# A change to a kernel

A Trainium2 kernel in raw Bass. Each change is traced through the code before it is run; then its result is given, and at the end why.

## The inputs

From the reference program:

~~~python
kernel_name = 'mk_macaron_d1_jaxref_r4_8cde1e'
~~~

The reference program's inputs, by name, type and shape:

~~~text
L0_attn_x: float32 [2, 2048, 256]
L0_attn_in_proj_w: float32 [1024, 256]
L0_attn_conv_w: float32 [512, 4]
L0_attn_conv_b: float32 [512]
L0_attn_x_proj_w: float32 [96, 512]
L0_attn_dt_proj_w: float32 [512, 64]
L0_attn_dt_proj_b: float32 [512]
L0_attn_A_log: float32 [512, 16]
L0_attn_D: float32 [512]
L0_attn_out_proj_w: float32 [256, 512]
L0_attn_c_fc_w: float32 [512, 256]
L0_attn_c_proj_w: float32 [256, 512]
L0_ffn_gate_w: float32 [8, 256]
L0_ffn_gate_b: float32 [8]
L0_ffn_W1: float32 [8, 256, 1024]
L0_ffn_b1: float32 [8, 1024]
L0_ffn_W2: float32 [8, 1024, 256]
L0_ffn_b2: float32 [8, 256]
~~~

## The kernel

This version passes the check below. Parts that the changes do not touch are left out, as marked.

~~~python
import math
import concourse.bass as bass
from concourse import mybir
from contextlib import ExitStack
FP32 = mybir.dt.float32
FP32R = mybir.dt.float32r
BF16 = mybir.dt.bfloat16
U32 = mybir.dt.uint32
ALU = mybir.AluOpType
ACT = mybir.ActivationFunctionType
AX = mybir.AxisListType
P = 128
TOKENS, D = 4096, 256
BATCH = 2
TT = TOKENS // P
DK = D // P
EXPERTS, FF, TOPK = 8, 1024, 2
CAP = 640
ROWS_E = TOPK * CAP
BLOCKS = EXPERTS * ROWS_E // P
CH = 256
CPE = ROWS_E // CH
CHT = CH // P
NCHUNK = EXPERTS * CPE
FK = FF // P
FP = FK // 2
DROPPED = 20000
LN_EPS = 1e-5
RMS_EPS = 1.1920928955078125e-07
DI, DS, DC, DR = 512, 16, 4, 64
EK = DI // P
CT = 512
CTT = CT // P
MCH = TOKENS // CT
XPR = DR + 2 * DS
W_IN, W_XP = 0, DK * 2 * DI
W_DT = W_XP + EK * XPR
W_OUT = W_DT + DI
W_FC = W_OUT + EK * D
W_PJ = W_FC + DK * 2 * D
W_ALL = W_PJ + EK * D
C_CW, C_CB, C_DB, C_D, C_AL, C_ALL = 0, 4, 5, 6, 7, 7 + DS
def sem_maker(nc, C, tag):
    def get(name, own=False):
        full = f"{tag}_{name}" if own else f"{tag[0]}_{name}"
        if full not in C["sems"]:
            C["sems"][full] = C["whole"].enter_context(nc.semaphore(full))
        return C["sems"][full]
    return get
def buf_maker(nc, ctx, tag):
    return lambda name, shape, dt=FP32: ctx.enter_context(nc.sbuf_tensor(f"{tag}_{name}", shape, dt))
def chain(eng, sem, before=0):
    count = [0]
    def link(instruction):
        count[0] += 1
        instruction.then_inc(sem, 1)
        eng.wait_ge(sem, before + count[0])
    return link
def route(nc, tag, X, C, PS, R, raw, W1, W2, xrows, sums, x_dram):
    ctx = ExitStack()
    with ctx:
        sem, sb = sem_maker(nc, C, tag), buf_maker(nc, ctx, tag)
# ... lines 63 to 65 left out
        NX = 4
# ... lines 67 to 94 left out
        GT, NH = 4, 4
# ... lines 96 to 114 left out
        QUARTERS, HALVES = 4, 2
        Q = TT // QUARTERS
# ... lines 117 to 122 left out
            def store(h):
                for g in range(NX):
                    sp.wait_ge(xn_ok, h * NX + (g + 1))
                    sp.dma_start(xrows[bass.ds(h * (NX * 4 * P) + g * 4 * P, 4 * P), 0:D].rearrange("(t p) d -> p t d", p=P),
                                 xn[:, g, :, :]).then_inc(xn_out[g], 16)
# ... lines 128 to 149 left out
        def _(dve):
            V = nc.vector
# ... lines 152 to 161 left out
            def normed(out, t):
                return V.tensor_scalar(out, X[:, bass.ds(t, 1), :].rearrange("p o d -> p (o d)"),
                                       mean[:, bass.ds(t, 1)], rstd[:, bass.ds(t, 1)], ALU.subtract, ALU.mult)
            def statistics(q):
# ... lines 166 to 169 left out
                LINKS = 6
# ... lines 171 to 182 left out
            def norm(h, quarter):
                dve.wait_ge(rstd_ok, h * 2 + (quarter + 1))
                for g in (2 * quarter, 2 * quarter + 1):
                    dve.wait_ge(xn_free, h * NX + (g + 1))
                    dve.wait_ge(tp_ok, h * NX + (g + 1))
                    for a in range(4):
                        last = normed(xn[:, g, a, :], h * (2 * Q) + (g * 4 + a))
                    last.then_inc(xn_ok, 1)
# ... lines 191 to 271 left out
        def _(gp):
            G = nc.gpsimd
# ... lines 274 to 295 left out
        def _(act):
            with act.Fori(0, HALVES, 1) as h:
                for pair in range(0, NX, 2):
                    for g in range(2):
                        act.wait_ge(tp_ok, h * NX + (pair + g + 1 + TP0))
                        nc.scalar.activation(xnT[:, g, :, :], PS[:, 2 * g:2 * g + 2, :], ACT.Copy).then_inc(xnT_ok, 1)
                    for g in range(2):
                        act.wait_ge(lgp_ok, h * NX + (pair + g + 1))
                        nc.scalar.activation(lg[:, bass.ds(h * (NX * 4) + (pair + g) * 4, 4), :],
                                             PS[:, 4 + g, 0:4 * EXPERTS].rearrange("p (t e) -> p t e", e=EXPERTS),
                                             ACT.Copy).then_inc(lg_ok, 1)
            act.wait_ge(sh_ok, 1)
            nc.scalar.activation(lg[:, :, :], lg[:, :, :], ACT.Exp).then_inc(ex_ok, 1)
            with act.Fori(0, TT // (NH * GT), 1) as i:
                for g in range(NH):
# ... lines 311 to 313 left out
                    act.wait_ge(abs_ok, i * (2 * NH) + (2 * g + 1))
                    nc.scalar.activation(one, one, ACT.Relu, scale=-1.0, bias=1.0).then_inc(abs_ok, 1)
                    act.wait_ge(abs_ok, i * (2 * NH) + (2 * g + 2))
                    nc.scalar.activation(inblock[:, g, :, :, 1, :].rearrange("p c a s -> p (c a) s"), one, ACT.Copy,
                                         scale=part_no[:, :]).then_inc(block_ok, 1)
        @block.tensor
        def _(pe):
# ... lines 321 to 359 left out
def load_quarter(sp, W1, W2, raw, e, q):
    if q < 2:
        return sp.dma_start(raw[:, q, :], W1[bass.ds(e, 1), q * P:(q + 1) * P, :].rearrange("o p f -> p (o f)"))
    src = W2[bass.ds(e, 1), (q - 2) * 4 * P:(q - 1) * 4 * P, :].rearrange("o (j p) d -> p (o j) d", p=P)
    return sp.dma_start(raw[:, q, :].rearrange("p (j d) -> p j d", d=D), src)
def experts(nc, tag, C, PS, R, raw, xrows, sums, W1, W2, b2):
    ctx = ExitStack()
    with ctx:
        sem, sb = sem_maker(nc, C, tag), buf_maker(nc, ctx, tag)
# ... lines 369 to 394 left out
        TURN = 2 * CPE
        Y0, YB0, YF0 = 1, 2, CPE
        BEHIND = 3
        LANDED = 16 * CHT
        def chunks(eng, step):
            with eng.Fori(0, EXPERTS // 2 - 1, 1) as i:
                for c in range(TURN):
                    step(i, c, False)
            for c in range(TURN):
                step(EXPERTS // 2 - 1, c, True)
        def rows_of(eng, i, e2):
            return eng.value_load(R["rows"][0:1, bass.ds(i * 2 + e2, 1)], min_val=0, max_val=ROWS_E)
        def if_taken(eng, rows, c, work, signal):
            j = c % CPE
            if j < 2:
                return work()
            eng.sem_inc(passed, 1)
            with eng.If(rows > j * CH):
                work()
            with eng.Else():
                for s, so_far, n in signal:
                    eng.wait_ge(s, so_far)
                    eng.sem_inc(s, n)
        @block.sync
        def _(sp):
            def load_w(e, q):
                load_quarter(sp, W1, W2, raw, e, q).then_inc(wraw[q], 16)
            sp.dma_start(b2_all[:, :, :].rearrange("p e d -> p (e d)"), b2.to_broadcast([P, EXPERTS * D])).then_inc(b2_in, 16)
            def step(i, c, last):
                e2, j = divmod(c, CPE)
                if j < 4 and not (last and e2 == 1):
                    sp.wait_ge(wl_ok, i * 8 + (4 * e2 + j + 1))
                    load_w(i * 2 + (e2 + 1), j)
            chunks(sp, step)
        @block.gpsimd
        def _(gp):
            G = nc.gpsimd
            last_token = gp.to_reg(TOKENS - 1)
            def indices(i, c, buffer, table, done):
                e = c // CPE
                G.tensor_copy(buffer[:, e % 2, :], R[table][:, bass.ds(i * (TURN * CHT) + c * CHT, CPE * CHT)]).then_inc(done, 1)
                gp.wait_ge(done, i * 2 + (e + 1))
                gp.sem_inc(carried, 1)
            def column(buffer, c, t):
                at = (c % CPE) * CHT + t
                return bass.IndirectOffsetOnAxis(ap=buffer[:, (c // CPE) % 2, at:at + 1], axis=0)
            def gather(i, c):
                if c % CPE == 0:
                    indices(i, c, gix, "token", gx_ok)
                for t in range(CHT):
                    G.indirect_dma_start(out=xin[:, c % CPE, t, :], out_offset=None, in_=xrows, in_offset=column(gix, c, t),
                                         bounds_check=last_token, oob_is_err=False).then_inc(xin_ok[c % CPE], 16)
            def scatter(i, c):
                for t in range(CHT):
                    G.indirect_dma_start(out=sums, out_offset=column(six, c, t), in_=ysb[:, c % CPE, t, :], in_offset=None,
                                         compute_op=ALU.add, bounds_check=last_token, oob_is_err=False).then_inc(stored[c % CPE], 16)
            def settled(i, c):
                gp.wait_ge(stored[c % CPE], i * (2 * LANDED) + LANDED * (c // CPE + 1))
                gp.sem_inc(ysb_free, 1)
# ... lines 454 to 478 left out
        def _(pe):
            M = nc.tensor.matmul
            pe.sem_inc(y_ok, Y0)
            def turn(i, c, first=False):
                pe.wait_ge(xin_ok[c % CPE], i * (2 * LANDED) + LANDED * (c // CPE + 1))
                if not first:
                    pe.wait_ge(xl_ok, i * TURN + c)
                for k in range(DK):
                    for t in range(CHT):
                        last = nc.tensor.transpose(PS[:, B_XT, k * CH + t * P:k * CH + (t + 1) * P],
                                                   xin[:, c % CPE, t, k * P:(k + 1) * P], C["ident"][:, :])
                last.then_inc(xT_ok, 1)
            rows = [None]
            def up(i, c, first=False):
                e2, j = divmod(c, CPE)
                w = e2 % 2
                if j == 0:
                    pe.wait_ge(wl_ok, i * 8 + (4 * e2 + 2))
                pe.wait_ge(xl_ok, i * TURN + (c + 1))
                if_taken(pe, rows[0], c, lambda: up_products(i, c, w, first), [(s1_ok, i * (TURN * FP) + c * FP, FP)])
            def up_products(i, c, w, first):
                for pair in range(FP):
                    if not first:
                        pe.wait_ge(u_ok, i * (TURN * FP) + ((c - 1) * FP + pair + 1))
                    for m in range(2):
                        f = slice((2 * pair + m) * P, (2 * pair + m + 1) * P)
                        terms = [(wx[:, w, k, f], rx[:, c % 2, k, :]) for k in range(DK)
                                 for wx, rx in ((wh, xh), (wh, xl), (wl, xh))]
                        for n, (a, r) in enumerate(terms):
                            last = M(PS[:, B_S1 + pair, m * CH:(m + 1) * CH], a, r, start=(n == 0), stop=(n == len(terms) - 1))
                    last.then_inc(s1_ok, 1)
            def down(i, c):
                e2, j = divmod(c, CPE)
                w = e2 % 2
                if j == 0:
                    pe.wait_ge(wl_ok, i * 8 + (4 * e2 + 4))
                pe.wait_ge(hl_ok, i * (TURN * FP) + (c + 1) * FP)
                pe.wait_ge(yb_ok, i * TURN + (c - 1 + YB0))
                if_taken(pe, rows[0], c, lambda: down_products(c, w), [(y_ok, i * TURN + (c + Y0), 1)])
            def down_products(c, w):
                for t in range(CHT):
                    ts = slice(t * P, (t + 1) * P)
                    terms = [(hx[:, c % 2, f, ts], wx[:, w, 2 + f // 4, (f % 4) * D:(f % 4 + 1) * D])
                             for f in range(FK) for hx, wx in ((hh, wh), (hl, wh), (hh, wl))]
                    for n, (a, r) in enumerate(terms):
                        last = M(PS[:, B_Y + c % 2, t * D:(t + 1) * D], a, r, start=(n == 0), stop=(n == len(terms) - 1))
                last.then_inc(y_ok, 1)
# ... lines 526 to 528 left out
            def step(i, c, last):
                if c % CPE == 0:
                    rows[0] = rows_of(pe, i, c // CPE)
                if not (last and c + 2 >= TURN):
                    turn(*((i, c + 2) if c + 2 < TURN else (i + 1, c + 2 - TURN)))
                if not (last and c + 1 >= TURN):
                    up(*((i, c + 1) if c + 1 < TURN else (i + 1, c + 1 - TURN)))
                down(i, c)
            chunks(pe, step)
        @block.scalar
        def _(act):
            A = nc.scalar.activation
            def split_w(e2, i, q):
                act.wait_ge(wraw[q], i * 32 + 16 * (e2 + 1))
                A(wh[:, e2 % 2, q, :], raw[:, q, :], ACT.Copy).then_inc(wh_ok, 1)
            def rows(i, c):
                act.wait_ge(xT_ok, i * TURN + (c + 1))
                A(xh[:, c % 2, :, :].rearrange("p k c -> p (k c)"), PS[:, B_XT, :], ACT.Copy).then_inc(xh_ok, 1)
            taken = [None]
            def hidden(i, c):
                if_taken(act, taken[0], c, lambda: high(i, c), [(hh_ok, i * (TURN * FP) + c * FP, FP)])
            def high(i, c):
                for pair in range(FP):
                    act.wait_ge(u_ok, i * (TURN * FP) + (c * FP + pair + 1))
                    A(hh[:, c % 2, 2 * pair:2 * pair + 2, :], u[:, pair, :, :], ACT.Relu).then_inc(hh_ok, 1)
# ... lines 554 to 558 left out
            def step(i, c, last):
                e2, j = divmod(c, CPE)
                if j == 0:
                    taken[0] = rows_of(act, i, e2)
                if not (last and c + 2 >= TURN):
                    act.wait_ge(s1_ok, i * (TURN * FP) + (c + 1) * FP)
                    rows(*((i, c + 2) if c + 2 < TURN else (i + 1, c + 2 - TURN)))
                act.wait_ge(y_ok, i * TURN + (c + Y0))
                if not (last and c + 1 >= TURN):
                    hidden(*((i, c + 1) if c + 1 < TURN else (i + 1, c + 1 - TURN)))
                if j >= 1 and not (last and e2 == 1):
                    split_w(*((1, i) if e2 == 0 else (0, i + 1)), j - 1)
            chunks(act, step)
        @block.vector
        def _(dve):
            V = nc.vector
            dve.sem_inc(yb_ok, YB0)
            dve.sem_inc(ysb_free, YF0)
            def split_w(e2, i, q):
                dve.wait_ge(wh_ok, i * 8 + (4 * e2 + q + 1))
                V.tensor_tensor(wl[:, e2 % 2, q, :], raw[:, q, :], wh[:, e2 % 2, q, :].bitcast(FP32), ALU.subtract).then_inc(wl_ok, 1)
            def rows(i, c):
                dve.wait_ge(xh_ok, i * TURN + (c + 1))
                V.tensor_tensor(xl[:, c % 2, :, :].rearrange("p k c -> p (k c)"), PS[:, B_XT, :],
                                xh[:, c % 2, :, :].rearrange("p k c -> p (k c)").bitcast(FP32), ALU.subtract).then_inc(xl_ok, 1)
                if not (isinstance(i, int) and i == 0 and c == 0):
                    dve.wait_ge(picked, i * TURN + c)
                V.tensor_tensor(both_w[:, :, :], xin[:, c % CPE, :, D:D + TOPK],
                                R["pick"][:, bass.ds(i * (TURN * CHT) + c * CHT, CHT), :], ALU.mult).then_inc(part_w, 1)
                dve.wait_ge(part_w, i * TURN + (c + 1))
                V.tensor_tensor(wv[:, c % CPE, :], both_w[:, :, 0], both_w[:, :, 1], ALU.add).then_inc(picked, 1)
            taken = [None]
            def hidden(i, c):
                if_taken(dve, taken[0], c, lambda: bias_and_low(i, c),
                         [(u_ok, i * (TURN * FP) + c * FP, FP), (hl_ok, i * (TURN * FP) + c * FP, FP)])
            def bias_and_low(i, c):
                e2 = c // CPE
                def bias(pair):
                    dve.wait_ge(s1_ok, i * (TURN * FP) + (c * FP + pair + 1))
                    b1 = C["b1"][:, bass.ds(i * (2 * FK) + (e2 * FK + 2 * pair), 2)]
                    V.tensor_tensor(u[:, pair, :, :], PS[:, B_S1 + pair, :].rearrange("p (m c) -> p m c", m=2),
                                    b1.unsqueeze(2).to_broadcast([P, 2, CH]), ALU.add).then_inc(u_ok, 1)
                def low(pair):
                    dve.wait_ge(hh_ok, i * (TURN * FP) + (c * FP + pair + 1))
                    V.scalar_tensor_tensor(hl[:, c % 2, 2 * pair:2 * pair + 2, :], u[:, pair, :, :], 0.0,
                                           hh[:, c % 2, 2 * pair:2 * pair + 2, :].bitcast(FP32), ALU.max, ALU.subtract).then_inc(hl_ok, 1)
                bias(0)
                for pair in range(1, FP):
# ... lines 607 to 609 left out
            def out(i, c):
                e2 = c // CPE
                dve.wait_ge(y_ok, i * TURN + (c + 1 + Y0))
                dve.wait_ge(ysb_free, i * TURN + (c + 1))
                b2 = b2_all[:, bass.ds(i * 2 + e2, 1), :].rearrange("p o d -> p (o d)")
                V.tensor_tensor(ysb[:, c % CPE, :, :], PS[:, B_Y + c % 2, :].rearrange("p (t d) -> p t d", t=CHT),
                                b2.unsqueeze(1).to_broadcast([P, CHT, D]), ALU.add).then_inc(yb_ok, 1)
                dve.wait_ge(yb_ok, i * TURN + (c + 1 + YB0))
                for t in range(CHT):
                    y = ysb[:, c % CPE, t, :]
                    last = V.tensor_scalar(y, y, wv[:, c % CPE, t:t + 1], None, ALU.mult)
                last.then_inc(yw_ok, 1)
# ... lines 622 to 627 left out
            def step(i, c, last):
# ... lines 629 to 631 left out
                if not (last and c + 2 >= TURN):
                    dve.wait_ge(s1_ok, i * (TURN * FP) + (c + 1) * FP)
                    rows(*((i, c + 2) if c + 2 < TURN else (i + 1, c + 2 - TURN)))
                dve.wait_ge(y_ok, i * TURN + (c + Y0))
                if not (last and c + 1 >= TURN):
                    hidden(*((i, c + 1) if c + 1 < TURN else (i + 1, c + 1 - TURN)))
                out(i, c)
                if j >= 1 and not (last and e2 == 1):
                    split_w(*((1, i) if e2 == 0 else (0, i + 1)), j - 1)
            chunks(dve, step)
def mamba(nc, X, C, PS, sums, mamba_w, mamba_c, bc_dram):
    ctx = ExitStack()
    with ctx:
        sem, sb = sem_maker(nc, C, "m"), buf_maker(nc, ctx, "m")
        MW = sb("MW", [P, W_ALL])
        mc = sb("mc", [P, EK, C_ALL])
        A = sb("A", [P, EK, DS])
        skip = sb("skip", [P, EK, P])
        taps = sb("taps", [P, EK, DC, P])
        mask = sb("mask", [P, MCH + 1], U32)
        fmask = sb("fmask", [P, MCH + 1])
        st = sb("st", [P, 2 * CTT, 6])
        tk = sb("tk", [P, 5, TT])
        nmean, rstd, rrms, shift, rshift = (tk[:, n, :] for n in range(5))
        var = sb("var", [P, 2, 2 * CTT])
        mhalf = sb("mhalf", [P, 2, 2 * CTT])
        eps = sb("eps", [P, CTT])
        XI = sb("XI", [P, EK, DC - 1 + CT])
        U = sb("U", [P, 2, EK, CT])
        TH = sb("TH", [P, 6, CT])
        T3 = TH[:, 0:EK, :]
        def hid(e, n=1):
            at = e + 4 if e < 2 else e
            return TH[:, at:at + n, :]
        xrT = sb("xrT", [P, DK, CT])
        hT = sb("hT", [P, DK, CT])
        XR = sb("XR", [P, CTT, D])
        XP = sb("XP", [P, CTT, D])
        ssq = sb("ssq", [P, CTT])
        SZ = sb("SZ", [P, 2, CTT, DI])
        YT = sb("YT", [P, 2, CT])
        DT = sb("DT", [P, EK, CT])
        DTU = sb("DTU", [P, EK, CT])
        dB = sb("dB", [P, 2, 2, CT])
        NG = 4
        G = sb("G", [P, NG, 2, CT])
        HS = sb("HS", [P, CT])
        ST = sb("ST", [P, DS, EK])
        NBC = 4
        BC = sb("BC", [P, NBC, 2, CT])
        sp1 = sb("sp1", [P, 2, CT])
        XD = sb("XD", [P, CT])
        w_in, mc_in, dch, a_raw, a_ok, diag_ok = (sem(n) for n in ("w_in", "mc_in", "dch", "a_raw", "a_ok", "diag_ok"))
        var_ok, pow_ok, stat_ok, w_in2 = (sem(n) for n in ("var_ok", "pow_ok", "stat_ok", "w_in2"))
        CALLS = [(0, 1), (1, 1)] + [(n, 2) for n in range(2, MCH, 2)]
        landed, stat_ch = [sem(f"landed{n}") for n in range(len(CALLS))], sem("stat_ch")
        f_w, f_r = sem("f_w"), sem("f_r")
        b_w, b_r = ([sem(f"{n}{b}") for b in range(2)] for n in ("b_w", "b_r"))
        xr_ok, tail_ok, u_ok, sz_ok, joined = sem("xr_ok"), sem("tail_ok"), sem("u_ok"), sem("sz_ok"), sem("joined")
        sp_exp, sp_ln, dt_ok, dtu_ok = (sem(n) for n in ("sp_exp", "sp_ln", "dt_ok", "dtu_ok"))
        bc_out = sem("bc_out")
        b_in, c_in = ([sem(f"{n}_in{b}") for b in range(NBC)] for n in "bc")
        dA_ok, dB_ok, scanned, g_ok, p_ok, g_read, kept, p_kept = (sem(n) for n in (
            "dA_ok", "dB_ok", "scanned", "g_ok", "p_ok", "g_read", "kept", "p_kept"))
        c_free = sem("c_free")
        yz_ok, xn_ok, sq_ok, v_ok, rs_ok, hr_ok, q_ok = (sem(n) for n in (
            "yz_ok", "xn_ok", "sq_ok", "v_ok", "rs_ok", "hr_ok", "q_ok"))
        block = ctx.enter_context(nc.Block())
        B_H, B_Y, AHEAD = 2, 6, 2
        PAIRS = EK // 2
        STEPS = PAIRS * DS
        def on_pool(n, j):
            return j == 1 and n % 4 == 1
        SHARED = STEPS // 4
        def product(n, j):
            kind = on_pool(n, j)
            order = [(m, i) for m in range(STEPS) for i in range(2) if on_pool(m, i) == kind]
            return p_ok if kind else g_ok, len(order), order.index((n, j)) + 1
        def wait_product(eng, k, n, j):
            signal, each, so_far = product(n % STEPS, j)
            eng.wait_ge(signal, k * each + (so_far if n >= 0 else so_far - each))
        def state(n, j):
            return PS[:, B_H + 2 * (n % AHEAD) + j, :]
        ON_PE, ON_ACT, ON_DVE, ON_POOL = range(4)
        _ = None
        LATE = {
            ("dt", 2): (0, 1, _, _), ("dt", 3): (3, 4, _, _), ("sp", 1): (_, 6, _, _), ("add", 1): (_, _, _, 10),
            ("du", 1): (_, _, _, 13), ("sz", 0): (_, 15, _, _), ("g", 0): (18, 19, _, _), ("g", 1): (18, 19, _, _),
            ("xn", 0): (_, 30, _, _),
        }
        EARLY = {
            ("xr", 0): (_, 2, _, _), ("T", 0): (4, 5, _, _), ("T", 1): (5, 6, _, _), ("x", 0): (7, 8, _, _), ("x", 1): (8, 9, _, _),
            ("c", 0): (9, 10, _, _), ("c", 1): (10, 11, _, _), ("x", 2): (11, 12, _, _), ("x", 3): (12, 13, _, _), ("c", 2): (13, 14, _, _),
            ("c", 3): (14, 15, _, _), ("silu", 0): (_, 15, _, _), ("z", 0): (17, 18, _, _), ("xp", 0): (19, 20, _, _),
            ("dt", 0): (21, 22, _, _), ("dt", 1): (22, 23, _, _), ("sp", 0): (_, 24, _, _), ("z", 1): (26, 27, _, _),
            ("add", 0): (_, _, _, 28), ("du", 0): (_, _, _, 30), ("z", 2): (29, 30, _, _), ("z", 3): (30, 31, _, _),
        }
        BACK = {
# ... lines 730 to 735 left out
        RING = sorted((use for table in (LATE, EARLY, BACK) for use in table if table[use][ON_PE] is not None),
                      key=lambda use: [table[use][ON_PE] for table in (LATE, EARLY, BACK) if use in table][0])
        BANK = {use: n % 2 for n, use in enumerate(RING)}
        def uses(turn, bank):
            late, early, back = turn not in ("end",), turn in ("first", "mid"), turn in ("mid", "last", "end")
            return [use for use in RING if BANK[use] == bank and (
                (late and use in LATE) or (early and use in EARLY) or (back and use in BACK))]
        def so_far(use, k):
            turn = k if use in LATE else k - 1 if use in EARLY else k + 1
            b = BANK[use]
            first, mid, last = (len(uses(t, b)) for t in ("first", "mid", "last"))
            if not isinstance(turn, int):
                return b, turn * mid + (first - mid) + uses("mid", b).index(use)
            kind = "first" if turn == 0 else "last" if turn == MCH - 1 else "end" if turn == MCH else "mid"
            base = 0 if turn == 0 else first + (min(turn, MCH - 1) - 1) * mid + (last if turn == MCH else 0)
            return b, base + uses(kind, b).index(use)
        F_FIRST, FIRST_BANK = {}, {}
# ... lines 753 to 757 left out
        FIRST = [("xr", 0)] + [use for use in F_FIRST if use[0] in "Txc"] + [
            ("xp", 0), ("dt", 0), ("dt", 1), ("sp", 0), ("add", 0), ("du", 0), ("z", 0), ("z", 1), ("z", 2), ("z", 3)]
        def in_first(use, k):
            return is_first(k) and use in F_FIRST
        def bank(use, k, rows=P):
            return PS[0:rows, FIRST_BANK[use] if in_first(use, k) else BANK[use], :]
        def wait_written(eng, use, k):
            if in_first(use, k):
                eng.wait_ge(f_w, F_FIRST[use] + 1)
            else:
                b, n = so_far(use, k)
                eng.wait_ge(b_w[b], n + 1)
        def wait_read(eng, k, *wanted, into=None):
            if in_first(wanted[0], k):
                eng.wait_ge(f_r, max(F_FIRST[use] for use in wanted) + 1)
                return
            for b in range(2):
                of_bank = [use for use in wanted if BANK[use] == b]
                if of_bank and not (into and BANK[into] == b):
                    eng.wait_ge(b_r[b], so_far(max(of_bank, key=RING.index), k)[1] + 1)
        def written(use, k):
            return f_w if in_first(use, k) else b_w[BANK[use]]
        def read(use, k):
            return f_r if in_first(use, k) else b_r[BANK[use]]
        SEND_AT = 26
        def run(eng, turn, front, back, last_yz):
            for p in FIRST:
                front(p, 0, 0)
            turn(0, 0, True, False)
            with eng.Fori(0, MCH // 2 - 1, 1) as i:
                turn(i * 2 + 1, 1, True, True)
                turn(i * 2 + 2, 0, True, True)
            turn(MCH - 1, 1, False, True)
            last_yz()
            for p in BACK:
                back(p, MCH - 1, 1)
        def items(engine, n, k, par, has_front, has_back, front, back):
            for p in LATE:
                if LATE[p][engine] == n:
                    front(p, k, par)
            for p in EARLY:
                if EARLY[p][engine] == n and has_front:
                    front(p, k + 1, 1 - par)
            for p in BACK:
                if BACK[p][engine] == n and has_back:
                    back(p, k - 1, 1 - par)
        def is_first(k):
            return isinstance(k, int) and k == 0
        def weights(at, width, tile, lo, n):
            return MW[:, at + tile * width + lo:at + tile * width + lo + n]
        @block.sync
        def _(sp):
            def load_sums(call):
                n, chunks = CALLS[call]
                sp.dma_start(X[:, n * CTT:(n + chunks) * CTT, :],
                             sums[n * CT:(n + chunks) * CT, :].rearrange("(t p) d -> p t d", p=P)).then_inc(landed[call], 16)
            load_sums(0)
            sp.dma_start(mc[:, :, :], mamba_c).then_inc(mc_in, 16)
# ... lines 816 to 820 left out
            def load(k, p, s):
                n = p * DS + s
                for j, landed in ((0, b_in), (1, c_in)):
                    if n >= NBC or not is_first(k):
                        if j == 0:
                            sp.wait_ge(dB_ok, k * STEPS + (n - NBC + 1))
                        else:
                            if on_pool((n - NBC) % STEPS, 1):
                                wait_product(sp, k, n - NBC, 1)
                                sp.sem_inc(c_free, 1)
                            wait_product(sp, k, n - NBC, 0 if on_pool((n - NBC) % STEPS, 1) else 1)
                    src = bc_dram[bass.ds(k, 1), j, s:s + 1, :].rearrange("o q t -> (o q) t")
                    sp.dma_start(BC[:, s % NBC, j, :], src.to_broadcast([P, CT])).then_inc(landed[s % NBC], 16)
            def send(k):
                wait_read(sp, k, ("xp", 0))
                sp.dma_start(bc_dram[bass.ds(k, 1), :, :, :].rearrange("o j s t -> (o j s) t"),
                             XD[DR:XPR, :]).then_inc(bc_out, 16)
            def front(p, k, par):
                if p == ("xp", 0):
                    send(k)
            def turn(k, par, has_front, has_back):
                sp.wait_ge(bc_out, k * 16 + 16)
                for p in range(PAIRS):
                    for s in range(DS):
                        load(k, p, s)
                        if p * DS + s == SEND_AT and has_front:
                            send(k + 1)
            run(sp, turn, front, lambda p, k, par: None, lambda: None)
        @block.tensor
        def _(pe):
            M = nc.tensor.matmul
            pe.wait_ge(w_in, 16)
            def wait_free(use, k):
                if in_first(use, k):
                    same = [m for other, m in F_FIRST.items() if FIRST_BANK[other] == FIRST_BANK[use] and m < F_FIRST[use]]
                    if same:
                        pe.wait_ge(f_r, max(same) + 1)
                    return
                b, n = so_far(use, k)
                if isinstance(n, int) and n == 0:
                    pe.wait_ge(f_r, len(F_FIRST))
                else:
                    pe.wait_ge(b_r[b], n)
            def gated_turned(p, k):
                e = p[1]
                pe.wait_ge(yz_ok, k * 2 + (e // 2 + 1))
                for a in range(CTT):
                    last = nc.tensor.transpose(bank(p, k)[:, a * P:(a + 1) * P], YT[:, e % 2, a * P:(a + 1) * P], C["ident"][:, :])
                return last
# ... lines 870 to 937 left out
            def turn(k, par, has_front, has_back):
                for p in range(PAIRS):
                    for s in range(DS):
                        n = p * DS + s
                        items(ON_PE, n, k, par, has_front, has_back, front, back)
                        if s == 0:
                            pe.wait_ge(u_ok, k + 1)
                            if is_first(k) and p == 0:
                                pe.wait_ge(f_r, len(F_FIRST))
                            else:
                                pe.wait_ge(yz_ok, k * 2 + p)
                            for j in range(2):
                                for a in range(CTT):
                                    ts = slice(a * P, (a + 1) * P)
                                    M(PS[:, B_Y + j, ts], U[:, par, 2 * p + j, ts], skip[:, 2 * p + j, :], start=(a == 0), stop=False)
                        for j in range(2):
                            wait_product(pe, k, n, j)
                            for a in range(CTT):
                                ts = slice(a * P, (a + 1) * P)
                                last = M(PS[:, B_Y + j, ts], G[:, n % NG, j, ts], C["ident"][:, :], is_transpose=True,
                                         start=False, stop=(s == DS - 1 and a == CTT - 1))
                        last.then_inc(g_read, 1)
            run(pe, turn, front, back, lambda: None)
        @block.scalar
        def _(act):
            def F(out, in_, func, **kw):
                return nc.scalar.activation(out, in_, func, **kw)
            def exp_set():
                act.preload_act_table_set("natural_log_exp_and_others")
# ... lines 967 to 969 left out
            def row(k, t):
                return X[:, bass.ds(k * CTT + t, 1), :].rearrange("p o d -> p (o d)")
            def col(a, k, t):
                return a[:, bass.ds(k * CTT + t, 1)]
            def front(p, k, par):
# ... lines 975 to 982 left out
                elif kind == "T":
                    F(xrT[:, n, :], bank(p, k), ACT.Copy).then_inc(read(p, k), 1)
                    if n == 1 and not is_first(k):
                        F(XI[:, :, 0:DC - 1], XI[:, :, CT:], ACT.Copy, scale=fmask[:, bass.ds(k, 1)]).then_inc(tail_ok, 1)
                elif kind == "x":
                    act.wait_ge(tail_ok, k + 1)
                    F(XI[:, n, DC - 1:], bank(p, k), ACT.Copy).then_inc(read(p, k), 1)
                elif kind == "c":
                    if not (isinstance(k, int) and k < 2):
                        act.wait_ge(dtu_ok, k * 2 - 2)
                        act.wait_ge(g_read, k * STEPS - (2 * STEPS - DS - 1))
                    F(U[:, par, n, :], bank(p, k), ACT.Silu if is_first(k) or n == EK - 1 else ACT.Identity,
                      bias=mc[:, n, C_CB:C_CB + 1]).then_inc(read(p, k), 1)
# ... lines 996 to 999 left out
                elif kind == "g":
                    F(T3[:, n, :], bank(p, k), ACT.Copy).then_inc(read(p, k), 1)
                elif kind == "z":
                    if not (isinstance(k, int) and k < 2):
                        act.wait_ge(yz_ok, k * 2 - 2)
                    F(SZ[:, par, n, :], bank(p, k), ACT.Copy).then_inc(read(p, k), 1)
                elif kind == "sz":
                    wait_read(act, k, *[("z", e) for e in range(EK)])
# ... lines 1008 to 1012 left out
                elif kind == "xp":
                    if not is_first(k):
                        act.wait_ge(bc_out, k * 16)
                    F(XD[0:XPR, :], bank(p, k, XPR), ACT.Copy).then_inc(read(p, k), 1)
                elif kind == "dt":
                    if n % 2 == 0:
# ... lines 1019 to 1025 left out
                elif kind == "sp":
                    wait_read(act, k, ("dt", 2 * n), ("dt", 2 * n + 1))
                    F(sp1[:, :, :], sp1[:, :, :], ACT.Exp, scale=-1.0).then_inc(sp_exp, 1)
                    act.wait_ge(sp_exp, k * 2 + (n + 1))
                    F(sp1[:, :, :], sp1[:, :, :], ACT.Ln, bias=1.0).then_inc(sp_ln, 1)
# ... lines 1031 to 1036 left out
            def back(p, k, par):
                kind, n = p
                if kind == "out":
                    wait_written(act, p, k)
                    F(XP[:, 2 * n:2 * n + 2, :].rearrange("p t d -> p (t d)"), bank(p, k), ACT.Copy).then_inc(read(p, k), 1)
                elif kind == "pj":
                    wait_written(act, p, k)
                    act.sem_inc(joined, 1)
                    x = X[:, bass.ds(k * CTT + 2 * n, 2), :]
                    F(x.rearrange("p t d -> p (t d)"), bank(p, k), ACT.Copy).then_inc(read(p, k), 1)
                elif kind == "sq":
                    wait_read(act, k, ("out", 0), ("out", 1))
                    for t in range(CTT):
                        last = F(XR[:, t, :], XP[:, t, :], ACT.Square, scale=1.0 / math.isqrt(D), accum_out=ssq[:, t:t + 1])
                    last.then_inc(sq_ok, 1)
                elif kind == "hr":
                    act.wait_ge(rs_ok, k + 1)
                    for t in range(CTT):
                        last = F(XR[:, t, :], XP[:, t, :], ACT.Copy, scale=ssq[:, t:t + 1])
                    last.then_inc(hr_ok, 1)
                elif kind == "g":
                    wait_written(act, p, k)
                    F(T3[:, n, :], bank(p, k), ACT.Copy).then_inc(read(p, k), 1)
                elif kind == "hT":
                    wait_written(act, p, k)
                    F(hT[:, n, :], bank(p, k), ACT.Copy).then_inc(read(p, k), 1)
                elif kind == "fc":
                    wait_written(act, p, k)
                    F(hid(n)[:, 0, :], bank(p, k), ACT.Relu).then_inc(read(p, k), 1)
                elif kind == "q":
                    wait_read(act, k, ("fc", 2 * n), ("fc", 2 * n + 1))
                    F(hid(2 * n, 2), hid(2 * n, 2), ACT.Square).then_inc(q_ok, 1)
            def decay(k, p, s):
                if is_first(k) and p == 0 and s == 0:
                    act.wait_ge(a_ok, 1)
                    wait_read(act, k, ("z", 3))
                if s == 0:
                    act.wait_ge(dt_ok, k * 2 + (p + 1))
                for j in range(2):
                    e, n = 2 * p + j, p * DS + s
                    if not (is_first(k) and n < AHEAD):
                        if on_pool((n - AHEAD) % STEPS, j):
                            act.wait_ge(scanned, k * (2 * STEPS) + (2 * (n - AHEAD) + j + 1))
                        else:
                            wait_product(act, k, n - AHEAD, j)
                        act.wait_ge(kept, k * STEPS + (n - AHEAD + 1))
                    F(state(n, j), DT[:, e, :], ACT.Exp, scale=A[:, e, s:s + 1]).then_inc(dA_ok, 1)
            def keep(k, p, s):
                n = p * DS + s
                F(ST[:, s, 2 * p + 1:2 * p + 2], HS[:, CT - 1:CT], ACT.Copy, scale=fmask[:, bass.ds(k + 1, 1)]).then_inc(p_kept, 1)
            def turn(k, par, has_front, has_back):
                if is_first(k):
                    for s in range(AHEAD):
                        decay(k, 0, s)
                for p in range(PAIRS):
                    for s in range(DS):
                        n = p * DS + s
                        if n + AHEAD < STEPS:
                            decay(k, (n + AHEAD) // DS, (n + AHEAD) % DS)
                        elif has_front:
                            decay(k + 1, 0, n + AHEAD - STEPS)
                        if on_pool(n, 1):
                            keep(k, p, s)
                        items(ON_ACT, n, k, par, has_front, has_back, front, back)
                        if n == LATE["sz", 0][ON_ACT] and not has_front:
                            exp_set()
            run(act, turn, front, back, lambda: None)
        @block.gpsimd
        def _(gp):
            G_ = nc.gpsimd
            def factors(call, n, chunks):
                sl = bass.ds(n * CTT, chunks * CTT)
                gp.wait_ge(var_ok, call + 1)
                G_.tensor_tensor(tk[:, 1:3, sl], tk[:, 1:3, sl], mhalf[:, :, 0:chunks * CTT], ALU.pow).then_inc(pow_ok, 1)
                gp.wait_ge(pow_ok, call * 3 + 1)
                G_.tensor_tensor(rrms[:, sl], rrms[:, sl], rstd[:, sl], ALU.mult).then_inc(pow_ok, 1)
                G_.tensor_tensor(shift[:, sl], nmean[:, sl], rstd[:, sl], ALU.mult).then_inc(pow_ok, 1)
                gp.wait_ge(pow_ok, call * 3 + 3)
                G_.tensor_tensor(rshift[:, sl], nmean[:, sl], rrms[:, sl], ALU.mult).then_inc(stat_ok, chunks)
            for call, (n, chunks) in enumerate(CALLS):
                factors(call, n, chunks)
            def front(p, k, par):
                kind, n = p
                es = slice(2 * n, 2 * n + 2)
                if kind == "add":
                    gp.wait_ge(sp_ln, k * 2 + (n + 1))
                    G_.tensor_tensor(DT[:, es, :], DT[:, es, :], sp1[:, :, :], ALU.add).then_inc(dt_ok, 1)
                elif kind == "du":
                    gp.wait_ge(u_ok, k + 1)
                    gp.wait_ge(dt_ok, k * 2 + (n + 1))
                    G_.tensor_tensor(DTU[:, es, :], DT[:, es, :], U[:, par, es, :], ALU.mult).then_inc(dtu_ok, 1)
            def back(p, k, par):
                kind, n = p
                if kind == "v":
                    gp.wait_ge(sq_ok, k + 1)
                    G_.tensor_tensor(ssq[:, :], ssq[:, :], eps[:, :], ALU.add).then_inc(v_ok, 1)
                    gp.wait_ge(v_ok, k + 1)
                    G_.tensor_tensor(ssq[:, :], ssq[:, :], mhalf[:, 0, 0:CTT], ALU.pow).then_inc(rs_ok, 1)
            def weigh(k, n):
                gp.wait_ge(scanned, k * (2 * STEPS) + (2 * n + 2))
                gp.wait_ge(c_in[n % NBC], k * (16 * STEPS // NBC) + 16 * (n // NBC + 1))
                if not (is_first(k) and n < NG):
                    gp.wait_ge(g_read, k * STEPS + (n - NG + 1))
                G_.tensor_tensor(G[:, n % NG, 1, :], HS[:, :], BC[:, n % NBC, 1, :], ALU.mult).then_inc(p_ok, 1)
            def turn(k, par, has_front, has_back):
                for p in range(PAIRS):
                    es = slice(2 * p, 2 * p + 2)
                    gp.wait_ge(dtu_ok, k * 2 + (p + 1))
                    for s in range(DS):
                        n = p * DS + s
                        gp.wait_ge(b_in[s % NBC], k * (16 * STEPS // NBC) + 16 * (n // NBC + 1))
                        if not (is_first(k) and n < 2):
                            gp.wait_ge(scanned, k * (2 * STEPS) + (2 * n - 2))
                        G_.tensor_tensor(dB[:, s % 2, :, :], DTU[:, es, :], BC[:, s % NBC, 0:1, :].to_broadcast([P, 2, CT]),
                                         ALU.mult).then_inc(dB_ok, 1)
                        if n >= 2 and on_pool(n - 2, 1):
                            weigh(k, n - 2)
                        items(ON_POOL, n, k, par, has_front, has_back, front, back)
            run(gp, turn, front, back, lambda: None)
        @block.vector
        def _(dve):
            V = nc.vector
            link = chain(dve, dch)
            V.memset(mhalf[:, :, :], -0.5)
            V.memset(eps[:, :], RMS_EPS)
            link(V.memset(fmask[:, :], 1.0))
            link(V.memset(mask[:, :].bitcast(mybir.dt.int32), -1))
            V.memset(ST[:, :, :], 0.0)
            V.memset(XI[:, :, 0:DC - 1], 0.0).then_inc(tail_ok, 1)
            for k in range(0, MCH, MCH // BATCH):
                V.memset(fmask[:, k:k + 1], 0.0)
                link(V.memset(mask[:, k:k + 1].bitcast(mybir.dt.int32), 0))
            def tile(k, t, n=1):
                x = X[:, bass.ds(k * CTT + t, n), :]
                return x.rearrange("p o d -> p (o d)") if n == 1 else x
            LINKS = 10
            def statistics(call, n, chunks):
# ... lines 1174 to 1178 left out
                w = chunks * CTT
                mn, rs, rr = (a[:, bass.ds(n * CTT, w)] for a in (nmean, rstd, rrms))
                v, dif, s = var[:, 0, 0:w], var[:, 1, 0:w], st[:, 0:w, :]
                V.tensor_tensor(mn, s[:, :, 1], s[:, :, 4], ALU.add)
# ... lines 1183 to 1193 left out
            def constants():
                dve.wait_ge(mc_in, 16)
                for e in range(EK):
                    for t in range(DC):
                        V.tensor_scalar(taps[:, e, t, :], C["ident"][:, :], mc[:, e, C_CW + t:C_CW + t + 1], None, ALU.mult)
                    last = V.tensor_scalar(skip[:, e, :], C["ident"][:, :], mc[:, e, C_D:C_D + 1], None, ALU.mult)
                last.then_inc(diag_ok, 1)
                dve.wait_ge(a_raw, 1)
                V.tensor_scalar(A[:, :, :], A[:, :, :], -1.0, None, ALU.mult).then_inc(a_ok, 1)
            statistics(0, *CALLS[0])
            constants()
            for call in range(1, len(CALLS)):
                statistics(call, *CALLS[call])
            def gated(k, p, par):
                dve.wait_ge(sz_ok, k + 1)
                dve.wait_ge(g_read, k * STEPS + (p + 1) * DS)
                if p == 1:
                    wait_written(dve, ("g", 1), k)
                elif not is_first(k):
                    wait_written(dve, ("g", 3), k - 1)
                apart = "p j (a d) -> p j a d"
                V.tensor_tensor(YT[:, :, :].rearrange(apart, d=P), PS[:, B_Y:B_Y + 2, :].rearrange(apart, d=P),
                                SZ[:, par, :, 2 * p * P:(2 * p + 2) * P].rearrange("p a (j d) -> p j a d", d=P), ALU.mult).then_inc(yz_ok, 1)
            def turn(k, par, has_front, has_back):
                for p in range(PAIRS):
                    for s in range(DS):
                        n = p * DS + s
                        for j in range(2):
                            e = 2 * p + j
                            dve.wait_ge(dA_ok, k * (2 * STEPS) + (2 * n + j + 1))
                            if j == 0:
                                dve.wait_ge(dB_ok, k * STEPS + (n + 1))
                            so_far = n // 4
                            if on_pool(n, j) and not (is_first(k) and so_far == 0):
                                dve.wait_ge(p_ok, k * SHARED + so_far)
                                dve.wait_ge(p_kept, k * SHARED + so_far)
                            V.tensor_tensor_scan(HS[:, :] if on_pool(n, j) else state(n, j), state(n, j), dB[:, s % 2, j, :], ST[:, s, e:e + 1],
                                                 ALU.mult, ALU.add).then_inc(scanned, 1)
                        if n == DS + 1:
                            gated(k, 0, par)
                        elif n == 0 and has_back:
                            gated(k - 1, 1, 1 - par)
                        def weigh(j):
                            dve.wait_ge(scanned, k * (2 * STEPS) + (2 * n + j + 1))
                            V.tensor_tensor(G[:, n % NG, j, :], state(n, j), BC[:, s % NBC, 1, :], ALU.mult).then_inc(g_ok, 1)
                        dve.wait_ge(c_in[s % NBC], k * (16 * STEPS // NBC) + 16 * (n // NBC + 1))
                        if not (is_first(k) and n < NG):
                            dve.wait_ge(g_read, k * STEPS + (n - NG + 1))
                        weigh(0)
                        dve.wait_ge(scanned, k * (2 * STEPS) + (2 * n + 2))
                        last = 1 if on_pool(n, 1) else 2
                        at = B_H + 2 * (n % AHEAD)
                        V.tensor_tensor(ST[:, s, 2 * p:2 * p + last].bitcast(U32), PS[:, at:at + last, CT - 1].bitcast(U32),
                                        mask[:, bass.ds(k + 1, 1)].to_broadcast([P, last]), ALU.bitwise_and).then_inc(kept, 1)
                        if not on_pool(n, 1):
                            weigh(1)
            run(dve, turn, lambda p, k, par: None, lambda p, k, par: None, lambda: gated(MCH - 1, 1, 1))
def build(nc, x, gate, gate_b, b1, b2, w1, w2, mamba_w, mamba_c, out):
    ctx = ExitStack()
    with ctx:
        keep = buf_maker(nc, ctx, "keep")
        X = keep("X", [P, TT, D])
        C = {
# ... lines 1257 to 1261 left out
        PS = ctx.enter_context(nc.psum_tensor("PS", [P, 8, 512], FP32))
        xrows = nc.dram_tensor("xrows", (TOKENS, D + TOPK), FP32, kind="Internal").ap()
        sums = nc.dram_tensor("sums", (TOKENS, D), FP32, kind="Internal").ap()
        setup(nc, C, gate, gate_b, b1)
        tokens_to_experts(nc, "0", X, C, PS, xrows, sums, w1, w2, b2, x)
        bc_dram = nc.dram_tensor("bc_rows", (MCH, 2, DS, CT), FP32, kind="Internal").ap()
# ... lines 1268 to 1270 left out
def tokens_to_experts(nc, n, X, C, PS, xrows, sums, w1, w2, b2, x_dram):
    ctx = ExitStack()
    with ctx:
        sb = buf_maker(nc, ctx, f"layer{n}")
        R = dict(token=sb("token", [P, BLOCKS], U32), dest=sb("dest", [P, BLOCKS], U32),
                 rows=sb("rows", [P, EXPERTS], U32), pick=sb("pick", [P, BLOCKS, TOPK]))
        raw = sb("raw", [P, 4, FF])
        route(nc, "r" + n, X, C, PS, R, raw, w1, w2, xrows, sums, x_dram)
        experts(nc, "e" + n, C, PS, R, raw, xrows, sums, w1, w2, b2)
def clear(nc, C, tags):
    numbers = sorted(h.num for name, h in C["sems"].items() if name.split("_")[0] in tags)
    with nc.Block() as block:
        @block.gpsimd
        def _(gp):
            start = 0
            for n in range(1, len(numbers) + 1):
                if n == len(numbers) or numbers[n] != numbers[n - 1] + 1:
                    gp.sem_clear(range(numbers[start], numbers[n - 1] + 1))
                    start = n
def setup(nc, C, gate, gate_b, b1):
    ctx = ExitStack()
    with ctx:
        sem = sem_maker(nc, C, "s")
        loaded, made = sem("loaded"), sem("made")
        ints = ctx.enter_context(nc.sbuf_tensor("ints", [P, 2, EXPERTS], mybir.dt.int32))
        block = ctx.enter_context(nc.Block())
        @block.sync
        def _(sp):
            sp.dma_start(C["gate"][:, :, :], gate).then_inc(loaded, 16)
            sp.dma_start(C["gb"][:, :], gate_b.to_broadcast([P, EXPERTS])).then_inc(loaded, 16)
            sp.dma_start(C["b1"][:, :], b1).then_inc(loaded, 16)
            sp.wait_ge(loaded, 48)
        @block.gpsimd
        def _(gp):
            G = nc.gpsimd
# ... lines 1306 to 1317 left out
def kernel(**inputs):
# ... lines 1319 to 1322 left out
    def g(name):
        return np.asarray(inputs[name])
    def tiles(a):
        return np.ascontiguousarray(a.reshape(-1, P, a.shape[1]).transpose(1, 0, 2))
    def block_of(a):
        t = tiles(a)
        return t.reshape(P, -1)
# ... lines 1330 to 1348 left out
    for name, a in arrays.items():
        feed[name] = np.ascontiguousarray(a)
        args.append(nc.dram_tensor(name, a.shape, _mybir.dt.from_np(a.dtype), kind="ExternalInput").ap())
    args.append(nc.dram_tensor("out", (TOKENS, D), _mybir.dt.float32, kind="ExternalOutput").ap())
# ... lines 1353 to 1356 left out
~~~

## The check

Each version is built for the chip and then run in the instruction-level simulator with its race detector on. The run must end, and the outputs must be finite and agree with the reference within bounds. A version can fail by a data race, a semaphore race, a deadlock, NaN or inf, wrong values, a read of memory that it has not written, or a refusal by the build. The simulator fills memory that was never written with NaN and refuses most reads of bytes that still belong to an earlier tile.

## Change 1, to the kernel above

~~~diff
--- before.py
+++ after.py
@@ -675,7 +675,7 @@
         dB = sb("dB", [P, 2, 2, CT])
         NG = 4
         G = sb("G", [P, NG, 2, CT])
-        HS = sb("HS", [P, CT])
+        HS = sb("HS", [P, 2, CT])
         ST = sb("ST", [P, DS, EK])
         NBC = 4
         BC = sb("BC", [P, NBC, 2, CT])
@@ -701,8 +701,8 @@
         PAIRS = EK // 2
         STEPS = PAIRS * DS
         def on_pool(n, j):
-            return j == 1 and n % 4 == 1
-        SHARED = STEPS // 4
+            return j == 1 and n % 2 == 1
+        SHARED = STEPS // 2
         def product(n, j):
             kind = on_pool(n, j)
             order = [(m, i) for m in range(STEPS) for i in range(2) if on_pool(m, i) == kind]
@@ -1083,7 +1083,7 @@
                     F(state(n, j), DT[:, e, :], ACT.Exp, scale=A[:, e, s:s + 1]).then_inc(dA_ok, 1)
             def keep(k, p, s):
                 n = p * DS + s
-                F(ST[:, s, 2 * p + 1:2 * p + 2], HS[:, CT - 1:CT], ACT.Copy, scale=fmask[:, bass.ds(k + 1, 1)]).then_inc(p_kept, 1)
+                F(ST[:, s, 2 * p + 1:2 * p + 2], HS[:, n // 2 % 2, CT - 1:CT], ACT.Copy, scale=fmask[:, bass.ds(k + 1, 1)]).then_inc(p_kept, 1)
             def turn(k, par, has_front, has_back):
                 if is_first(k):
                     for s in range(AHEAD):
@@ -1137,7 +1137,7 @@
                 gp.wait_ge(c_in[n % NBC], k * (16 * STEPS // NBC) + 16 * (n // NBC + 1))
                 if not (is_first(k) and n < NG):
                     gp.wait_ge(g_read, k * STEPS + (n - NG + 1))
-                G_.tensor_tensor(G[:, n % NG, 1, :], HS[:, :], BC[:, n % NBC, 1, :], ALU.mult).then_inc(p_ok, 1)
+                G_.tensor_tensor(G[:, n % NG, 1, :], HS[:, n // 2 % 2, :], BC[:, n % NBC, 1, :], ALU.mult).then_inc(p_ok, 1)
             def turn(k, par, has_front, has_back):
                 for p in range(PAIRS):
                     es = slice(2 * p, 2 * p + 2)
@@ -1223,11 +1223,11 @@
                             dve.wait_ge(dA_ok, k * (2 * STEPS) + (2 * n + j + 1))
                             if j == 0:
                                 dve.wait_ge(dB_ok, k * STEPS + (n + 1))
-                            so_far = n // 4
-                            if on_pool(n, j) and not (is_first(k) and so_far == 0):
+                            so_far = n // 2 - 1
+                            if on_pool(n, j) and not (is_first(k) and n < 4):
                                 dve.wait_ge(p_ok, k * SHARED + so_far)
                                 dve.wait_ge(p_kept, k * SHARED + so_far)
-                            V.tensor_tensor_scan(HS[:, :] if on_pool(n, j) else state(n, j), state(n, j), dB[:, s % 2, j, :], ST[:, s, e:e + 1],
+                            V.tensor_tensor_scan(HS[:, n // 2 % 2, :] if on_pool(n, j) else state(n, j), state(n, j), dB[:, s % 2, j, :], ST[:, s, e:e + 1],
                                                  ALU.mult, ALU.add).then_inc(scanned, 1)
                         if n == DS + 1:
                             gated(k, 0, par)
~~~

### Trace

1. The diff by hunk.
   - `HS` grows from `[P, CT]` to `[P, 2, CT]` in SBUF, 2048 more bytes per partition.
   - `on_pool` becomes `n % 2 == 1` for `j == 1`, and `SHARED` becomes `STEPS // 2`. This reaches `p_ok`, `g_ok`, `c_free`, `p_kept` and `product`.
   - `keep` (ACT) reads `HS[:, n // 2 % 2, CT-1:CT]`.
   - `weigh` (Pool) reads `HS[:, n // 2 % 2, :]`.
   - The DVE turn uses `so_far = n // 2 - 1`, skips its waits when `is_first(k)` and `n < 4`, and scans into `HS[:, n // 2 % 2, :]`.

2. Constants. `DI = 512` gives `EK = 4`, `PAIRS = 2`, `STEPS = 32`. On-pool steps used to be 1, 5, ..., 29, which is 8. They are now 1, 3, ..., 31, which is 16. `SHARED = 16` agrees with this. `product` builds its order from `on_pool`, so `each` is 16 for `p_ok` and 64 - 16 = 48 for `g_ok`. The new `HS` adds 2 KiB. The full space sum cannot be formed from the printed lines, since `C` is left out, and the growth is small.

3. Does the two-slot `HS` lose a value before its readers finish? Slots run n = 1:0, 3:1, 5:0, 7:1, 29:0, 31:1. The scan at n = 5 of turn 0 waits for `p_ok >= 1` and `p_kept >= 1`, meaning the product and keep of n = 1, the last user of slot 0. At n = 17 the wait is 7, covering odd steps through 13, slot 0 again. At n = 1 of turn 1 it is 16 - 1 = 15, which is through n = 29 of turn 0, slot 0. At n = 3 it is 16, through n = 31, slot 1. The arithmetic is consistent if every on-pool step really increments both semaphores.

4. Is `ST[:, s, 2p+1]` safe between turns? The scan of turn k at n reads what `keep(k-1, n)` wrote. Turn 1, n = 1 waits for 15 keeps, well past the first. Turn 1, n = 31 waits for 16 + 14 = 30, past the 16th. The DVE `bitwise_and` writes only column `2 * p` when `last = 1`, so it does not touch the ACT column. The new wait is weaker than the old one relative to the turn but still covers this read.

5. Does `keep` read `HS` after its scan? In the ACT turn, `decay` for n + 2 runs first. For on-pool n it executes `act.wait_ge(scanned, ... (2 * (n - AHEAD) + j + 1))`. For n = 1 this is `scanned >= 4`, the second scan of step 1. For n = 31 with `has_front`, `decay(k + 1, 0, 1)` waits for 64(k + 1) - 2 + 2, so turn 0 waits for 64: covered. In the last turn `has_front` is False and n + 2 = 33, so no decay runs before `keep(7, 31)`. ACT may then read `HS` slot 1 with no wait on the scan of step 31. Formerly the highest on-pool step was 29, whose decay of 31 still ran. That is an unordered access, but it belongs to turn 7.

6. Which instructions increment `p_ok`? Only `weigh` on Pool, by 1. Its caller in the Pool turn is:
   `if n >= 2 and on_pool(n - 2, 1): weigh(k, n - 2)`.
   First trips: n = 2 tests step 0, no. n = 3 tests step 1 and weighs it, `p_ok` 1. n = 5 weighs step 3, `p_ok` 2. Middle: n = 17 weighs step 15, `p_ok` 8. Last: n = 31 weighs step 29, `p_ok` 15. The loop ends at n = 31. Step 31 would need n = 33, and no line after the loop weighs it. At the next turn n = 0 and n = 1 fail `n >= 2`. The Pool `front` and `back` shown handle `add`, `du` and `v` only. So each turn supplies 15 increments where `product` counts 16, and `G[:, 3, 1, :]` for step 31 has no writer. The old set ended at 29, which n = 31 served exactly.

7. Who waits for the sixteenth? On PE at turn 0, n = 31, j = 1, `wait_product(pe, k, n, j)` is `p_ok >= 16`. The `g_read` increment of step 31 comes after it, so `g_read` stays at 31.

8. Can turn 1 supply the missing increment and let PE pass with stale `G`? The next `weigh` is `weigh(1, 1)`, reached in Pool's n = 3 iteration, which first waits for `scanned >= 64 + 4 = 68`. DVE finishes turn 0: its `weigh(0)` at n = 31 needs `g_read >= 28`, and step 31's scan needs `p_ok >= 14`; both are reachable. In turn 1 at n = 0, DVE does at most two scans, `scanned` 66, then meets `elif n == 0 and has_back: gated(k - 1, 1, 1 - par)`. That executes `dve.wait_ge(g_read, 0 * STEPS + 2 * DS)`, which is 32. The two scans of turn 1, n = 1 lie behind it on the same queue. Thus `scanned` cannot reach 68.

9. The cycle closes: PE waits for `p_ok` 16, Pool's next increment needs `scanned` 68, DVE needs `g_read` 32, and that needs PE. SP is caught too: for c rows of turn 1, n = 3, `load` tests step -1, i.e. 31, and waits for `p_ok >= 16`. ACT cannot help, because it increments neither `p_ok` nor `scanned` in the printed lines.

10. Does anything stop earlier in turn 0? At n = 5 the DVE scan needs `weigh(0, 1)`, run by Pool at n = 3 after `scanned >= 4`; DVE reaches that independently. SP's c load for n = 5 needs the same product, and Pool's n = 3 iteration needs only earlier loads. At n = 31 the scan needs the product of 27, run in Pool's iteration 29. Ring slots also hold: `weigh(0, 5)` waits for `g_read >= 2`, the read of step 1's slot. C-row reuse waits for both the Pool product and DVE's j = 0 product. No earlier data race appears in these lines. The operands stay fp32 SBUF for Pool, legal as before, and the new `HS` slices are contiguous.

11. Weighing. Two faults exist: the missing `weigh(k, 31)`, which holds every schedule at the end of turn 0, and the unguarded `keep(7, 31)` in turn 7, which is never reached. The first dominates. The forecast is a hang: PE on `p_ok >= 16`, DVE in `gated`, and Pool and SP behind them.

Verdict before the run: it deadlocks (chance of passing: 2 in 100).

### Result

The version deadlocked.

~~~text
DeadlockException: Deadlock detected!
simulate(): machine quiescent with 14 timeline(s) still parked — deadlock:
  Core 0: DVE waits for PE, PE waits for PL, PL waits for DVE.
  The program has branches, so an instruction said to be still to come may never run.
  Core 0: DVE is stuck at I-22258 (FusedRegOps, just before kernel.py:1215): m_g_read (Sem216) is 31 and must be >= 32. PE I-8055 (Matmult, kernel.py:957) would add 1, but comes 3 instructions after I-8052, where PE is stuck; 96 more instructions would add to it.
  Core 0: PE is stuck at I-8052 (Matmult, kernel.py:957): m_p_ok (Sem215) is 15 and must be >= 16. PL I-12559 (TensorTensor, kernel.py:1140) would add 1, but comes 3 instructions after I-12551, where PL is stuck; 44 more instructions would add to it.
  Core 0: PL is stuck at I-12551 (TensorTensor, kernel.py:1150): m_scanned (Sem213) is 66 and must be >= 68. DVE I-13902 (TensorScalarPtr, kernel.py:1230) adds 1 on each pass of its loop, and DVE is stuck in that loop at
~~~

## Trying a fix

Steps 6 to 9 found it: PE holds at `m_p_ok` 15 of 16, Pool at `m_scanned` 66 of 68, DVE at `m_g_read` 31 of 32. A repair that keeps step 31 on Pool must supply `weigh(k, 31)` before Pool's next turn. Step 5's unguarded `keep(7, 31)` needs its own `scanned` wait.

~~~diff
--- before.py
+++ after.py
@@ -1084,4 +1084,5 @@
             def keep(k, p, s):
                 n = p * DS + s
+                act.wait_ge(scanned, k * (2 * STEPS) + (2 * n + 2))
                 F(ST[:, s, 2 * p + 1:2 * p + 2], HS[:, n // 2 % 2, CT - 1:CT], ACT.Copy, scale=fmask[:, bass.ds(k + 1, 1)]).then_inc(p_kept, 1)
             def turn(k, par, has_front, has_back):
@@ -1153,4 +1154,5 @@
                             weigh(k, n - 2)
                         items(ON_POOL, n, k, par, has_front, has_back, front, back)
+                weigh(k, STEPS - 1)
             run(gp, turn, front, back, lambda: None)
         @block.vector
~~~

Each turn now gives `p_ok` 16 increments. The added product needs `scanned` at 64(k + 1), which DVE reaches with the `dB` of step 31 already made and only 14 earlier products, so no new cycle forms. The wait in `keep` repeats the one in `decay` except in turn 7, where it orders the `HS` read. The remaining risk is a hazard in left-out lines or in later turns that the hang hid; it looks small. Chance of passing: 90 in 100.

The patched version passed the check.

The patched version passes, not run on a chip. It cures the hang and keeps all 16 Pool steps. "before Pool's next turn" is too strict: a call ahead of that turn's wait for `scanned` 64(k + 1) + 4 would do. Placed ahead of the next turn, as here, it gives up making that turn's first `dB` before scan 31. "except in turn 7" holds for step 31 only. No run tested the wait in `keep` alone, so its need is not proven.

## Why change 1 failed

The rule is that a wait needs a reachable increment; it comes from the code and the message. Before the change the set `n % 4 == 1` ended at 29, the last step that Pool's lag of two serves within a turn. A chip would hang too (not run): the Trainium skill's "Debugging Trainium Hangs" names unsatisfiable semaphore waits as a cause.

The trace in hindsight. The forecast before the first run was right. Step 6 decided it by counting the calls of `weigh` against `product`, and steps 7 to 9 built the cycle that the message prints. The result settles that nothing printed or left out supplies the sixteenth increment before the stop, and that turn 0 reaches its last step. The second fault, `keep(7, 31)` with no wait on its scan, was never reached by the failing version. The patched version gives it that wait, so no run shows what it would have done without one.

To carry over. When more steps of a software-pipelined loop are handed to an engine that serves them a fixed distance late, check that the last such step is still served, in the loop or after it, ahead of any wait that cannot end without it, and compare increments per turn with the per-turn constant in every wait. Where a read is ordered only by work done ahead for a later step, check the last steps of the last turn, where that work is absent.
